# A change to a kernel

A Trainium2 kernel in raw Bass. Each change is traced through the code before it is run; then its result is given, and at the end why.

## The inputs

The reference program's inputs, by name, type and shape:

~~~text
L0_attn_x: float32 [4, 512, 128]
L0_attn_wq: float32 [1024, 128]
L0_attn_bq: float32 [1024]
L0_attn_wk: float32 [1024, 128]
L0_attn_bk: float32 [1024]
L0_attn_wv: float32 [1024, 128]
L0_attn_bv: float32 [1024]
L0_attn_wo: float32 [128, 1024]
L0_attn_bo: float32 [128]
L0_ffn_keys: float32 [16, 128]
L0_ffn_w1: float32 [16, 512, 128]
L0_ffn_b1: float32 [16, 512]
L0_ffn_w2: float32 [16, 128, 512]
L0_ffn_b2: float32 [16, 128]
L0_ffn_rw: float32 [16, 128]
L0_ffn_rb: float32 [16]
L0_c: float32 [4, 128]
L0_wmod: float32 [128, 768]
~~~

## The kernel

This version passes the check below. Parts that the changes do not touch are left out, as marked.

~~~python
import concourse.bass as bass
from concourse import mybir
from contextlib import ExitStack
B, S, E = 4, 512, 128
H, DH = 16, 64
HP = H * DH // 128
TOK = B * S
QT = S // 128
NX, F, TOPK = 16, 512, 4
FT = F // 128
UNITS = HP * B
STEPS = UNITS * QT
WS = 16.0
SCORE_SCALE = DH ** -0.5
INV = 256.0
# ... lines 16 to 18 left out
ROUND = float(3 * 2 ** 22)
PHASES = [17, 16, 46]
FROM = [0, 17, 33]
BLOCKS = sum(PHASES)
FIRST_HALF = FROM[2] + 47 - PHASES[0]
PAGES = S * B // 128
REGION = (PAGES + 1) * 128
# ... lines 26 to 32 stand in the diff
def slot_a(u, i):
    b, hp = divmod(u, HP)
    if i == 0:
# ... lines 36 to 84 left out
def adaln_block(nc, x, c_t, wmod, w_qkv, b_qk, bv_t, wo_t, bo_rows, keys_t, rw_t, rb_row, w12, b2,
                cos_sin, future, identity, tri, numbers, blank, dummies, out):
    f32, f16, bf16, u32 = mybir.dt.float32, mybir.dt.float16, mybir.dt.bfloat16, mybir.dt.uint32
    ALU = mybir.AluOpType
    ACT = mybir.ActivationFunctionType
    AX = mybir.AxisListType
    ds = bass.ds
    JOBS, JOB_AT, JOB_DONE = middle_counts()
    with ExitStack() as ctx:
        def sb(name, shape, dt=f32):
            return ctx.enter_context(nc.sbuf_tensor(name, shape, dt))
        def sem(name):
            return ctx.enter_context(nc.semaphore(name))
        b2_flat = nc.dram_tensor("b2_flat", (2, NX, E), f16).ap()
        xg = nc.dram_tensor("xg", (NX * REGION + PHASES[2] * 128, ROW // 2), u32).ap()
        xg_pages = xg.rearrange("(n p) e -> n p e", p=128)
        yk = nc.dram_tensor("yk", (ROWS + SPARE * 128, E), f32).ap()
# ... lines 102 to 112 left out
        def early(cols, dt=f32):
# ... lines 114 to 118 left out
        future_raw = early(128)
# ... lines 120 to 129 left out
        ident = sb("ident", [128, 128])
        ident_b = sb("ident_b", [128, 128], bf16)
        future_b = sb("future_b", [128, 128], bf16)
        rope = sb("rope", [128, 2, S])
        bqk = sb("bqk", [128, 2, HP])
# ... lines 135 to 149 left out
        back_row = tmp[:, 0, QT * TOPK * NX:QT * (TOPK + 1) * NX].rearrange("p (t x) -> p t x", t=QT)
# ... lines 151 to 162 left out
        ident_h = sb("ident_h", [128, 128], f16)
# ... lines 164 to 182 left out
        taken = sb("taken", [128, QT, NX], f16)
        taken_sum = sb("taken_sum", [128, NX], f16)
        prior = sb("prior", [128, B, NX], f16)
# ... lines 186 to 194 left out
        ceil_half = sb("ceil_half", [128, NX])
        done_by = sb("done_by", [128, 2, NX])
# ... lines 197 to 213 stand in the diff
        w1_all = [raw_wide[0][:, :], raw_wide[1][:, :], stage[:, :]]
        w1_now = [part[:, 0:F].bitcast(f16).rearrange("p (q f) -> p q f", q=2) for part in w1_all]
        b1_now = [part[:, F:REC1] for part in w1_all]
        w2_now = [rot_s[0], rot_s[1], p_sb[QT - 1][0], p_sb[QT - 1][1]]
        y_all = vo[1][:, :, :, :].rearrange("p g i d -> p (g i d)")
        y_sb = [y_all[:, n * E:(n + 1) * E] for n in range(YR)]
        ot_all = ot[:, :, :].rearrange("p n s -> p (n s)")
        g_f32 = [qk[:, n // 2, n % 2, :] for n in range(GR)]
# ... lines 222 to 224 left out
        bank = [ctx.enter_context(nc.psum_tensor(f"bank{n}", [128, 512], f32)) for n in range(2)]
# ... lines 226 to 229 left out
        ld_c, ld_wm, ld_k, ld_b, ld_bv = sem("ld_c"), sem("ld_wm"), sem("ld_k"), sem("ld_b"), sem("ld_bv")
        ld_wv, ld_wqk, ld_wo = sem("ld_wv"), sem("ld_wqk"), sem("ld_wo")
        ld_x = [sem(f"ld_x{b}") for b in range(B)]
        consts, cleared, bias_scaled, masks_here = (sem(n) for n in (
            "consts", "cleared", "bias_scaled", "masks_here"))
        silu_e, silu_v, mod_mm, mod_ev, wide_mm, wide_ev = (sem(n) for n in (
            "silu_e", "silu_v", "mod_mm", "mod_ev", "wide_mm", "wide_ev"))
        split_hi, split_lo, dve_own, pool_own = sem("split_hi"), sem("split_lo"), sem("dve_own"), sem("pool_own")
        ln_var, ln_rstd, ln_xn, ln_tr, ln_f32, ln_hi, ln_lo = (sem(n) for n in (
            "ln_var", "ln_rstd", "ln_xn", "ln_tr", "ln_f32", "ln_hi", "ln_lo"))
        v0_mm, v0_a, v0_v = sem("v0_mm"), sem("v0_a"), sem("v0_v")
        bv_here, gates_kept = sem("bv_here"), sem("gates_kept")
        mid_ready, mid_free = sem("mid_ready"), sem("mid_free")
        swapped = [sem(f"swapped{m}") for m in range(2)]
        sin_done, cos_done, rot_sum, qk_hi_done, qk_lo_done = (sem(n) for n in (
            "sin_done", "cos_done", "rot_sum", "qk_hi_done", "qk_lo_done"))
        score_mm, maxed, exp_done, pt_mm, pt_a, pt_b, pv_mm, o_inv, o_ev, inverted, inv_high = (sem(n) for n in (
            "score_mm", "maxed", "exp_done", "pt_mm", "pt_a", "pt_b", "pv_mm", "o_inv", "o_ev", "inverted", "inv_high"))
        fw_ld, fw_hi, fw_lo, fw2_ld = sem("fw_ld"), sem("fw_hi"), sem("fw_lo"), sem("fw2_ld")
        half_sum, gated, added = sem("half_sum"), sem("gated"), sem("added")
        tok_norm, tok_scaled, tok_ready, row_hi, row_lo = sem("tok_norm"), sem("tok_scaled"), sem("tok_ready"), sem("row_hi"), sem("row_lo")
        keys_done, shifted, top_exp, w4_ready, taken_ready, slots_ready, owner_ready, found_ready = (sem(n) for n in (
            "keys_done", "shifted", "top_exp", "w4_ready", "taken_ready", "slots_ready", "owner_ready", "found_ready"))
# ... lines 253 to 259 stand in the diff
        given = [sem(f"given{n}") for n in range(YR)]
        picked = [sem(f"picked{n}") for n in range(2 * QT)]
        fin, fin_pool, stored = [sem(f"fin{g}") for g in range(2)], sem("fin_pool"), sem("stored")
# ... lines 263 to 270 left out
        def early_parts_used(engine):
# ... lines 272 to 275 left out
            engine.wait_ge(masks_here, 3)
        block = ctx.enter_context(nc.Block())
        @block.sync
        def _(sp):
# ... lines 280 to 284 left out
            sp.dma_start(ident[:, :], identity).then_inc(ld_wm, 16)
            sp.dma_start(wm, wmod.rearrange("p (m e) -> p m e", m=6)).then_inc(ld_wm, 16)
            sp.dma_start(w_raw[:, 0:2048], w_qkv[:, 0:2048]).then_inc(ld_wqk, 16)
            sp.dma_start(rope[:, :, :], cos_sin).then_inc(ld_b, 16)
            sp.dma_start(bqk[:, :, :], b_qk).then_inc(ld_b, 16)
            sp.dma_start(w_raw[:, 2048:3072], w_qkv[:, 2048:3072]).then_inc(ld_wv, 16)
            sp.dma_start(future_raw, future).then_inc(ld_b, 16)
# ... lines 292 to 331 left out
            sp.wait_ge(o_ev, 3 * HP)
            sp.dma_start(b2_rows, b2_flat.rearrange("n x e -> (n x) e")).then_inc(b2_here, 16)
# ... lines 334 to 351 stand in the diff
            def load_rows(half, n):
                if n == 0:
                    for s in range(YR):
                        sp.wait_ge(given[s], 16 * len(range(s, (FIRST_HALF, BLOCKS)[half], YR)))
                if half and n < 2 * QT - BY_POOL:
                    sp.wait_ge(fin[0], n + 1)
                elif half:
                    sp.wait_ge(fin[0], n + 1)
                sp.dma_start(y_sel[n], yk[(half * 2 * QT + n) * 512:(half * 2 * QT + n + 1) * 512, :].rearrange("(p k) e -> p k e", k=TOPK)).then_inc(picked[n], 16)
# ... lines 361 to 384 left out
        def _(pe):
            mm = nc.tensor.matmul
            def three(dst, a_hi, a_lo, b_hi, b_lo):
                mm(dst, a_hi, b_hi, start=True, stop=False)
                mm(dst, a_hi, b_lo, start=False, stop=False)
                return mm(dst, a_lo, b_hi, start=False, stop=True)
# ... lines 391 to 396 left out
            pe.wait_ge(ld_wm, 32)
# ... lines 398 to 409 left out
            def project(u, m):
# ... lines 411 to 417 left out
                cols = slice(hp * 128, hp * 128 + 128)
                three(bank[0][:, :], w_hi[:, m, cols], w_lo[:, m, cols], h_hi(b), h_lo(b)).then_inc(mid_ready, 1)
            def v_product(b, k, dst):
                t, part = divmod(k, 2)
                toks = slice(t * 128, (t + 1) * 128)
                cols = slice(part * 512, part * 512 + 512)
                return three(dst, h_hi(b)[:, toks], h_lo(b)[:, toks], w_hi[:, 2, cols], w_lo[:, 2, cols])
            def first_values(k):
                if k == 0:
                    pe.wait_ge(split_lo, 3)
                if 2 <= k < 6:
                    pe.wait_ge(wide_ev, k - 1)
                if k == 1:
                    pe.wait_ge(ln_f32, 1)
                if k == 7:
                    pe.wait_ge(v0_a, 1)
                v_product(0, k, bank[(7, 5, 1, 2, 3, 4, 6, 7)[k]][:, :]).then_inc(v0_mm, 1)
# ... lines 435 to 440 left out
            def job_on_pe(job):
# ... lines 442 to 472 left out
                elif kind == "wo":
                    b, part = job[1:]
                    heads = range(part * 4, part * 4 + 4)
                    pe.wait_ge(o_ev, b * HP + part * 4 + 4)
# ... lines 477 to 508 left out
            def scores(u, i):
# ... lines 510 to 512 left out
                if g >= 2:
                    pe.wait_ge(exp_done, 2 * g - 2)
                elif g == 0:
                    pe.wait_ge(v0_a, 4)
                    pe.wait_ge(v0_v, 4)
                    pe.wait_ge(masks_here, 3)
# ... lines 519 to 526 left out
            def transposes(g):
                i = g % QT
                for a in range(2):
                    pe.wait_ge(exp_done, g * 2 + a + 1)
# ... lines 531 to 538 left out
            def values(u):
                b, hp = divmod(u, HP)
                pe.wait_ge(pt_a, (u + 1) * QT)
                pe.wait_ge(pt_b, copies_by_dve((u + 1) * QT))
                if u:
                    pe.wait_ge(o_ev, u)
# ... lines 545 to 547 left out
                    pe.wait_ge(mid_free, JOB_DONE[("v", b, 7)])
                for j in range(QT):
                    for a in range(2):
# ... lines 551 to 561 stand in the diff
                    cols = slice(f * 128, (f + 1) * 128)
                    last = three(bank[4 + J % 3][:, cols], w1_now[J % W1R][:, 0, cols], w1_now[J % W1R][:, 1, cols],
                                 xt[J % XT][:, 0, :], xt[J % XT][:, 1, :])
                last.then_inc(up_mm, 1)
            def down(J):
                if J >= 2:
                    pe.wait_ge(y_ev, J - 1)
                else:
                    pe.wait_ge((pt_a, pt_b)[J], (STEPS, copies_by_dve(STEPS))[J])
                if J in FROM:
                    pe.wait_ge(mid_free, JOB_DONE[("table", FROM.index(J))])
                if J == 0:
                    pe.wait_ge(b2_here, 16)
                pe.wait_ge(gelu_done, J * FT + FT)
                dst = bank[2 + J % 2][:, 0:E]
                mm(dst, hot[:, J:J + 1].broadcast_to([2 * NX, 128]), b2_rows, start=True, stop=False)
                for f in range(FT):
                    cols = slice(f * 128, (f + 1) * 128)
                    last = mm(dst, g_f32[J % GR][:, cols], w2_now[J % W2R][:, cols], start=False, stop=f == FT - 1)
                last.then_inc(down_mm, 1)
            for g in range(STEPS + QT):
                u, i = divmod(g, QT)
                if u < UNITS:
                    scores(u, i)
                    if slot_a(u, i):
# ... lines 587 to 594 stand in the diff
                    transposes(g - LAG)
# ... lines 596 to 608 stand in the diff
            act.wait_ge(ld_c, 16)
            A(c_tmp[:, :], c_col[:, :], ACT.Exp, scale=-1.0).then_inc(silu_e, 1)
            def split_qkv(m):
                act.wait_ge((ld_wqk, ld_wqk, ld_wv)[m], 16)
                A(w_hi[:, m, :], w_raw[:, m * 1024:(m + 1) * 1024], ACT.Copy, scale=WS).then_inc(split_hi, 1)
            def ln_round(b):
# ... lines 615 to 618 left out
                A(h_hi(b), h_f32, ACT.Copy).then_inc(ln_hi, 1)
            def unscale(u, m):
# ... lines 621 to 623 left out
                elif n == 0:
                    act.wait_ge(bias_scaled, 1)
                act.wait_ge(mid_ready, JOB_AT[("qk"[m], u)])
                A(raw[m][:, :], bank[0][:, :], ACT.Identity, bias=bqk[:, m, u % HP:u % HP + 1],
                  scale=(-SCORE_SCALE / WS, 1.0 / WS)[m]).then_inc(mid_free, 1)
            def v_out(b, k, src):
                t, part = divmod(k, 2)
                return vo[b % 2][:, part * 4:part * 4 + 4, t, :], src.rearrange("p (g d) -> p g d", g=4)
# ... lines 632 to 639 stand in the diff
                A(gate[:, :, :], bank[1 + n][:, :].rearrange("p (b e) -> p b e", b=B), ACT.Copy).then_inc(wide_ev, 1)
            def first_values(k):
                act.wait_ge(v0_mm, k + 1)
                dst, src = v_out(0, k, bank[(7, 5, 1, 2, 3, 4, 6, 7)[k]][:, :])
                A(dst, src, ACT.Copy, scale=1.0 / WS).then_inc(v0_a, 1)
            act.wait_ge(consts, 1)
            act.wait_ge(wide_mm, 4)
            A(scale_b[:, :, :], bank[3][:, :].rearrange("p (b e) -> p b e", b=B), ACT.Identity, bias=ones[:, 0:1]).then_inc(wide_ev, 1)
            A(shift_b[:, :, :], bank[4][:, :].rearrange("p (b e) -> p b e", b=B), ACT.Copy).then_inc(wide_ev, 1)
            first_values(0)
            first_values(2)
            unscale(1, 0)
            first_values(4)
            unscale(1, 1)
            first_values(6)
            def exps(u, i):
# ... lines 656 to 659 left out
                for a in range(2):
                    k = 2 * i + a
                    A(p_sb[i][a][:, 0:n], pair[i % 2][:, a, 0:n], ACT.Exp, bias=row_max[u % 2][:, k:k + 1], scale=-1.0,
                      accum_out=row_sum[u % 2][:, k:k + 1]).then_inc(exp_done, 1)
            def evacuate(g):
                i = g % QT
                act.wait_ge(pt_mm, g * 2 + (2 if i == 0 else 1))
                if i == 0:
                    A(pt_all[:, :, 0, :], turned[:, :, 0:128], ACT.Copy).then_inc(pt_a, 1)
                    return
                A(pt_sb[0][:, i:4 * i + 1:3, :], bank[2][:, 0:(i + 1) * 128].rearrange("p (j k) -> p j k", k=128), ACT.Copy).then_inc(pt_a, 1)
            def job_on_act(job):
# ... lines 672 to 674 left out
                elif kind == "n":
                    act.wait_ge(mid_ready, JOB_AT[job])
                    A(ot[:, job[1] % 4, :], bank[0][:, :], ACT.Copy).then_inc(mid_free, 1)
                elif kind == "v" and job[2] < 5:
                    act.wait_ge(mid_ready, JOB_AT[job])
                    dst, src = v_out(job[1], job[2], bank[0][:, :])
                    A(dst, src, ACT.Copy, scale=1.0 / WS).then_inc(mid_free, 1)
                elif kind == "ln2":
                    act.wait_ge(mid_ready, JOB_AT[job])
                    act.wait_ge(ln_lo, min(B, job[1] + 3))
                    A(h_f32, bank[0][:, :], ACT.Copy).then_inc(mid_free, 1)
                    A(mid[:, :], bank[0][:, :], ACT.Square).then_inc(mid_free, 1)
            def row_round(b):
                act.wait_ge(tok_ready, b + 1)
                A(rows_of(b)[:, :, 0:E], tok_f32, ACT.Copy).then_inc(row_hi, 1)
            def top_exps(b):
                act.wait_ge(shifted, b + 1)
                A(w4[:, b, :, :], w4[:, b, :, :], ACT.Exp).then_inc(top_exp, 1)
            def expert_high(e):
# ... lines 694 to 696 left out
                A(fw[:, e, 0:F], stage[:, 0:F], ACT.Copy, scale=WS).then_inc(fw_hi, 1)
            def gelu(J):
                if J == 0:
                    act.wait_ge(score_mm, STEPS)
                if J >= GR:
                    act.wait_ge(down_mm, J - GR + 1)
                act.wait_ge(up_mm, J + 1)
                for f in range(FT):
# ... lines 705 to 718 stand in the diff
                job = slot_a(u, i) if u < UNITS else ("n", UNITS - 2) if i == 1 else None
                if job:
                    job_on_act(job)
                if i % 2 and u < UNITS:
                    exps(u, i)
                if 0 <= g - LAG < STEPS:
# ... lines 725 to 730 stand in the diff
                    expert_high(u // 2)
                if b + 1 < B and hp == 1 and i == 1:
                    ln_round(b + 1)
                if b == 0 and hp == 6 and i == 0:
                    act.wait_ge(ld_k, 16 * 6)
                    A(b2_hl[:, 0, :], b2_raw[:, :], ACT.Copy, scale=WS).then_inc(b2_hi_done, 1)
# ... lines 737 to 742 left out
            for J in range(BLOCKS + FLAG):
                if J in TAIL:
# ... lines 745 to 750 stand in the diff
                    row_round(B - 1)
                if J == 14:
                    top_exps(B - 1)
        @block.vector
        def _(dve):
# ... lines 756 to 780 left out
            def normalise(ln, b):
                dve.wait_ge(ln_rstd, LN_AT[(ln, b)])
                for t in range(QT):
                    last = v.tensor_scalar(tok_f32[:, t, :], x_tok[:, b * QT + t, :], mv[:, t, 0:1], rstd[:, t:t + 1],
                                           ALU.subtract, ALU.mult)
                last.then_inc((ln_xn, tok_norm)[ln - 1], 1)
            def modulate(b, src):
                v.tensor_scalar(h_f32, src, mod_t[:, 1, b:b + 1], mod_t[:, 0, b:b + 1], ALU.mult, ALU.add).then_inc(ln_f32, 1)
            def qkv_low(m):
                dve.wait_ge(split_hi, m + 1)
                v.scalar_tensor_tensor(w_lo[:, m, :], w_raw[:, m * 1024:(m + 1) * 1024], WS, w_hi[:, m, :],
# ... lines 792 to 797 stand in the diff
            dve.wait_ge(mod_ev, 1)
            step(v.tensor_scalar_add(mod_t[:, 1, :], mod_t[:, 1, :], 1.0))
            dve.wait_ge(ln_tr, 1)
            modulate(0, bank[5][:, :])
# ... lines 802 to 808 stand in the diff
            def v_out(b, k, src):
                t, part = divmod(k, 2)
                return vo[b % 2][:, part * 4:part * 4 + 4, t, :], src.rearrange("p (g d) -> p g d", g=4)
            def first_values(k):
# ... lines 813 to 829 stand in the diff
            first_values(7)
            v.memset(minus[:, :], -1.0).then_inc(consts, 1)
            v.memset(ones_h[:, :], 1.0).then_inc(consts, 1)
            def take_max(u, i):
                dve.wait_ge(score_mm, u * QT + i + 1)
                v.tensor_reduce(row_max[u % 2][:, 2 * i:2 * i + 2], pair[i % 2][:, :, 0:(i + 1) * 128],
                                axis=AX.X, op=ALU.min).then_inc(maxed, 1)
# ... lines 837 to 842 left out
            def invert(u):
                dve.wait_ge(exp_done, u * 8 + 8)
# ... lines 845 to 847 left out
            def keep_size(n, part):
# ... lines 849 to 855 left out
                else:
                    v.scalar_tensor_tensor(gate, sign, -1.0, gate, ALU.add, ALU.mult).then_inc(gates_kept, 1)
            def job_on_dve(job):
                kind = job[0]
                if kind == "n":
                    dve.wait_ge(mid_free, JOB_DONE[job])
                    dve.wait_ge(pv_mm, job[1] + 1)
                    v.tensor_tensor(ot[:, job[1] % 4, :], bank[1][:, :], ot[:, job[1] % 4, :], ALU.mult).then_inc(o_ev, 1)
                elif kind == "v":
                    t, part = divmod(job[2], 2)
                    dve.wait_ge(mid_ready, JOB_AT[job])
                    v.tensor_scalar(vo[job[1] % 2][:, part * 4:part * 4 + 4, t, :], bank[0][:, :].rearrange("p (g d) -> p g d", g=4),
                                    1.0 / WS, None, ALU.mult).then_inc(mid_free, 1)
                elif kind == "ln1":
                    dve.wait_ge(mid_ready, JOB_AT[job])
                    v.tensor_scalar(h_f32, bank[0][:, :], mod_t[:, 1, job[1]:job[1] + 1], mod_t[:, 0, job[1]:job[1] + 1],
                                    ALU.mult, ALU.add).then_inc(mid_free, 1)
# ... lines 873 to 894 left out
            def choose(b, part):
# ... lines 896 to 911 left out
                else:
                    with nc.allow_low_precision(reason="sums of at most 16 ones are exact"):
                        v.tensor_reduce(taken[:, :, :], onehot[:, :, :, :].rearrange("p t k x -> p t x k"),
                                        axis=AX.X, op=ALU.add).then_inc(taken_own, 1)
                        dve.wait_ge(taken_own, b + 1)
                        sums = v.tensor_reduce((taken_sum[:, :] if b else prior[:, 0, :]), taken[:, :, :].rearrange("p t x -> p x t"),
                                               axis=AX.X, op=ALU.add)
# ... lines 919 to 922 left out
            def weights_of(b, part):
# ... lines 924 to 926 left out
                pairs = rows_of(b)[:, :, 2 * E:ROW]
                if part == 0:
# ... lines 929 to 931 left out
                    step(v.tensor_tensor(w4[:, b, :, :], w4[:, b, :, :], w4_sum[:, :].unsqueeze(2).broadcast_to([128, QT, TOPK]),
                                         ALU.mult))
                elif part == 1:
                    dve.wait_ge(row_lo, b + 1)
                    step(v.tensor_tensor(spread[:, :, :, :], hot_now, w4[:, b, :, :].unsqueeze(3).broadcast_to(each), ALU.mult))
                    step(v.tensor_reduce(pairs.bitcast(f32).rearrange("p t (x two) -> p t x two", two=2)[:, :, :, 1],
                                         spread[:, :, :, :].rearrange("p t k x -> p t x k"), axis=AX.X, op=ALU.add))
# ... lines 939 to 945 stand in the diff
                if b:
                    step(v.tensor_copy(count[:, b, :], bank[0][:, QT * NX:(QT + 1) * NX]))
# ... lines 948 to 952 left out
            def slots_of(b, part):
                each = [128, QT, TOPK, NX]
                if part == 0:
                    step(v.tensor_tensor(onehot[:, :, :, :], onehot[:, :, :, :],
                                         rank[:, :, :].unsqueeze(2).broadcast_to(each), ALU.mult))
# ... lines 958 to 964 left out
            def plan(phase, part):
# ... lines 966 to 995 left out
                elif part == 2:
                    step(v.tensor_scalar(grid[:, 0:wide], upto[:, 0:wide], place, None, ALU.is_le))
                    step(v.tensor_tensor(first[:, 0:wide], base[:, 1:wide + 1], base[:, 0:wide], ALU.subtract))
                    step(v.tensor_tensor(first[:, 0:wide], first[:, 0:wide], grid[:, 0:wide], ALU.mult))
# ... lines 1000 to 1002 left out
                    step(v.tensor_tensor(grid[:, 0:wide], grid[:, 0:wide], ups, ALU.mult))
                    v.reduce_sum(found[:, 0:1], grid[:, 0:wide], AX.X).then_inc(found_ready, 1)
            def take_table(phase):
                n, j = PHASES[phase], FROM[phase]
                at_16 = num[0:2 * NX, 5 * NX + QT * TOPK + 1:5 * NX + QT * TOPK + 2]
# ... lines 1008 to 1014 stand in the diff
                    dve.wait_ge(ld_bv, 32)
                    v.tensor_copy(bv_wide, bv_col[:, :].unsqueeze(2).broadcast_to([128, HP, 128])).then_inc(bv_here, 1)
                if hp == 1 and i == 0:
                    dve.wait_ge(ld_k, 16 * 6)
                    v.scalar_tensor_tensor(k_w[:, :], k_t[:, :], 2.0, rw_sb[:, :], ALU.mult, ALU.add).then_inc(keys_done, 1)
                    v.scalar_tensor_tensor(k_neg[:, :], k_t[:, :], -1.0, k_t[:, :], ALU.mult, ALU.mult).then_inc(keys_done, 1)
# ... lines 1021 to 1026 left out
                if hp == 7 and i == 0:
                    dve.wait_ge(b2_hi_done, 1)
                    v.scalar_tensor_tensor(b2_hl[:, 1, :], b2_raw[:, :], WS, b2_hl[:, 0, :], ALU.mult, ALU.subtract).then_inc(b2_split, 1)
            def follow(b, hp, i):
# ... lines 1031 to 1045 left out
                elif at == (6, 2):
                    weights_of(b, 1)
                elif at == (6, 3):
                    weights_of(b, 2)
                elif at in ((7, 0), (7, 1)):
# ... lines 1051 to 1053 left out
            def place_expert(J):
                if J == 0:
                    dve.wait_ge(fw_lo, NX)
                    dve.wait_ge(fw2_ld, 16 * NX)
                    dve.wait_ge(rot_sum, 2 * UNITS)
# ... lines 1059 to 1065 stand in the diff
                v.tensor_copy(w1_all[J % W1R], records[:, ds(e, 1), 0:REC1].squeeze(1))
# ... lines 1067 to 1072 stand in the diff
                if u < UNITS:
                    take_max(u, i)
                job = slot_a(u, i) if u < UNITS else ("n", UNITS - 2) if i == 1 else None
# ... lines 1076 to 1079 left out
                if 0 <= g - LAG < STEPS:
                    evacuate(g - LAG)
                if b and u < UNITS and (hp, i) == (2, 3):
                    dve.wait_ge(added, b)
# ... lines 1084 to 1089 stand in the diff
                    e = u // 2
                    dve.wait_ge(fw_hi, e + 1)
                    v.scalar_tensor_tensor(fw[:, e, F:2 * F], stage[:, 0:F], WS, fw[:, e, 0:F], ALU.mult, ALU.subtract).then_inc(fw_lo, 1)
# ... lines 1093 to 1109 left out
            def add_up(half, n):
# ... lines 1111 to 1114 left out
                step(v.tensor_reduce(total, y_sel[n].rearrange("p k e -> p e k"), axis=AX.X, op=ALU.add))
                step(v.tensor_tensor(total, total, gate_b[:, t // QT, :], ALU.mult))
                v.tensor_tensor(x_tok[:, t, :], x_tok[:, t, :], total, ALU.add).then_inc(fin[half], 1)
# ... lines 1118 to 1123 stand in the diff
                if J == 5:
                    job_on_dve(TAIL[4])
# ... lines 1126 to 1161 left out
        def _(pool):
# ... lines 1163 to 1172 left out
            def rotated(u, m):
                n = 2 * u + m
                pool.wait_ge(swapped[m], 32 * (u + 1))
                g.tensor_tensor(raw[m][:, :], raw[m][:, :], rope[:, 0, :], ALU.mult).then_inc(cos_done, 1)
# ... lines 1177 to 1181 left out
            def inverse_parts(u):
# ... lines 1183 to 1185 left out
                g.tensor_scalar(inv_parts[:, 0, :], row_inv[:, :], INV, None, ALU.mult).then_inc(inv_high, 1)
                pool.wait_ge(inv_high, 2 * u + 1)
                g.tensor_scalar(row_inv[:, :], row_inv[:, :], INV, None, ALU.mult).then_inc(inv_high, 1)
# ... lines 1189 to 1194 left out
            def add_attention(b):
# ... lines 1196 to 1199 left out
                g.tensor_tensor(part, part, gate_a[:, b, :].unsqueeze(1).broadcast_to(every), ALU.mult).then_inc(gated, 1)
                pool.wait_ge(gated, b + 1)
                g.tensor_tensor(tiles, tiles, part, ALU.add).then_inc(added, 1)
            def scale_tokens(b):
                pool.wait_ge(wide_ev, 4)
                pool.wait_ge(tok_norm, b + 1)
                g.tensor_tensor(tok_f32, tok_f32, scale_b[:, b, :].unsqueeze(1).broadcast_to(every), ALU.mult).then_inc(tok_scaled, 1)
# ... lines 1207 to 1211 left out
            def send(b, tile, k):
# ... lines 1213 to 1216 left out
                g.indirect_dma_start(out=xg, out_offset=bass.IndirectOffsetOnAxis(ap=slot[:, b, tile, k:k + 1], axis=0),
                                     in_=hb_words[:, b, tile * (ROW // 2):(tile + 1) * (ROW // 2)], in_offset=None).then_inc(scattered[b], 16)
            def sends(b, some):
# ... lines 1220 to 1228 stand in the diff
                total, two = tmp[:, 0, 0:E], tmp[:, 1, 0:2 * E].rearrange("p (k e) -> p k e", k=2)
                pool.wait_ge(picked[n], 32)
                step(g.tensor_tensor(two, y_sel[n][:, 0:2, :], y_sel[n][:, 2:4, :], ALU.add))
                step(g.tensor_tensor(total, two[:, 0, :], two[:, 1, :], ALU.add))
                step(g.tensor_tensor(total, total, gate_b[:, t // QT, :], ALU.mult))
                g.tensor_tensor(x_tok[:, t, :], x_tok[:, t, :], total, ALU.add).then_inc(fin_pool, 1)
            rsqrt(1, 0)
            pool.wait_ge(ld_b, 48)
# ... lines 1237 to 1239 left out
            for u in range(UNITS):
                b, hp = divmod(u, HP)
# ... lines 1242 to 1278 left out
def kernel(**inputs):
# ... lines 1280 to 1286 left out
    laid = {
# ... lines 1288 to 1294 left out
        "bo_rows": np.broadcast_to(arr("L0_attn_bo"), (128, E)),
        "keys_t": arr("L0_ffn_keys").T,
        "rw_t": arr("L0_ffn_rw").T,
        "rb_row": arr("L0_ffn_rb").reshape(1, NX),
        "w12": np.concatenate([
            arr("L0_ffn_w1").transpose(0, 2, 1),
            arr("L0_ffn_b1").reshape(NX, FT, 128).transpose(0, 2, 1),
            arr("L0_ffn_w2").transpose(0, 2, 1).reshape(NX, FT, 128, E).transpose(0, 2, 1, 3).reshape(NX, 128, FT * E)], axis=2),
        "b2": arr("L0_ffn_b2"),
        "tri": np.triu(np.ones((128, 128), np.float16), 1),
        "numbers": np.concatenate([
            np.broadcast_to(np.concatenate([np.arange(NX), np.arange(NX) * REGION, np.arange(NX) * (PAGES + 1)]), (128, 3 * NX)),
            np.arange(S * TOPK).reshape(QT, 128, TOPK).transpose(1, 0, 2).reshape(128, -1),
# ... lines 1308 to 1316 stand in the diff
    angle = np.concatenate([freqs, freqs], axis=1).astype(np.float64).T
    sign = np.where(np.arange(DH) % 2 == 0, -1.0, 1.0)[:, None]
    table = np.stack([np.cos(angle), np.sin(angle) * sign], axis=1)
    laid["cos_sin"] = np.concatenate([table, table], axis=0).astype(np.float32)
    query, key = np.arange(128)[:, None], np.arange(128)[None, :]
    laid["future"] = np.where(key > query, -NEG, 0.0).astype(np.float32)
    laid["identity"] = np.eye(128, dtype=np.float32)
    nc = bacc.Bacc("TRN2", target_bir_lowering=False, num_devices=1)
    arrays, aps = {}, {}
    for name, a in laid.items():
        a = np.ascontiguousarray(a)
# ... lines 1328 to 1333 left out
~~~

## The check

Each version is built for the chip and then run in the instruction-level simulator with its race detector on. The run must end, and the outputs must be finite and agree with the reference within bounds. A version can fail by a data race, a semaphore race, a deadlock, NaN or inf, wrong values, a read of memory that it has not written, or a refusal by the build. The simulator fills memory that was never written with NaN and refuses most reads of bytes that still belong to an earlier tile.

## Change 1, to the kernel above

~~~diff
--- before.py
+++ after.py
@@ -26,7 +26,7 @@
 SPARE = NX + PHASES[2]
 ROWS = B * S * TOPK
 PT_BLOCKS = 3 * (QT - 1) + QT
-XT, YR, GR, W1R, W2R = 16, 32, 4, 3, 4
+RX, XT, YR, GR, W1R, W2R = 12, 4, 32, 4, 3, 4
 ROW = 2 * E + 4 * NX
 REC1, REC = F + FT, 2 * F + FT
 FLAG = 2
@@ -197,17 +197,18 @@
         found = sb("found", [128, 2])
         slot_f = sb("slot_f", [128, QT, TOPK])
         slot = sb("slot", [128, B, QT, TOPK], u32)
-        owner = sb("owner", [1, 3, BLOCKS], u32)
+        owner = sb("owner", [1, 2, BLOCKS], u32)
         fill_at = sb("fill_at", [1, NX], u32)
         hot = sb("hot", [2 * NX, BLOCKS], f16)
-        back = sb("back", [128, BLOCKS, 2], u32)
-        gate_of = back[:, :, :].bitcast(f32)
+        pair_of = sb("pair_of", [128, BLOCKS + 1, 2])
+        row_of = sb("row_of", [128, BLOCKS + 1], u32)
         end = [0]
         def late(cols, dt=f32):
             words = cols if dt == f32 else cols // 2
             part = vo[0][:, :, :, :].rearrange("p g i d -> p (g i d)")[:, end[0]:end[0] + words]
             end[0] += words
             return part if dt == f32 else part.bitcast(dt)
+        rows_in = [late(ROW, f16) for _ in range(RX)]
         xt = [late(2 * E, f16).rearrange("p (h t) -> p h t", h=2) for _ in range(XT)]
         b2_rows = late(E, f16)[0:2 * NX, :]
         assert end[0] <= HP * QT * 128
@@ -253,7 +254,8 @@
         fill_ready, filled, taken_own = sem("fill_ready"), sem("filled"), sem("taken_own")
         b2_hi_done, b2_split, b2_out, b2_here = sem("b2_hi_done"), sem("b2_split"), sem("b2_out"), sem("b2_here")
         scattered = [sem(f"scattered{b}") for b in range(B)]
-        ld_xt = [sem(f"ld_xt{n}") for n in range(XT)]
+        ld_rows = [sem(f"ld_rows{n}") for n in range(RX)]
+        tr_mm, xt_a, xt_v, pair_here, row_here = sem("tr_mm"), sem("xt_a"), sem("xt_v"), sem("pair_here"), sem("row_here")
         up_mm, gelu_done, down_mm, y_ev = (sem(n) for n in (
             "up_mm", "gelu_done", "down_mm", "y_ev"))
         expert_here, y_pool = sem("expert_here"), sem("y_pool")
@@ -334,18 +336,17 @@
             def load_tile(J):
                 for phase in range(3):
                     if J == FROM[phase]:
-                        sp.wait_ge(owner_ready, 3 * phase + 3)
+                        sp.wait_ge(owner_ready, 2 * phase + 2)
                         for b in ((0, 1), (2,), (3,))[phase]:
                             sp.wait_ge(scattered[b], 16 * QT * TOPK)
                 if J == FROM[2]:
                     sp.wait_ge(filled, 16 * NX)
                     sp.wait_ge(cleared, 16 * 8)
-                if J >= XT:
-                    sp.wait_ge(up_mm, J - XT + 1)
+                if J >= RX:
+                    sp.wait_ge(tr_mm, J - RX + 1)
+                    sp.wait_ge(pair_here, J - RX + 1)
                 page = sp.value_load(owner[0:1, 1, J:J + 1], min_val=0, max_val=NX * (PAGES + 1) + PHASES[2] - 1)
-                sp.dma_start_transpose(out=xt[J % XT], in_=xg_pages[ds(page, 1), :, 0:E].squeeze(0).bitcast(f16)).then_inc(ld_xt[J % XT], 16)
-                pair_at = sp.value_load(owner[0:1, 2, J:J + 1], min_val=E // 2, max_val=E // 2 + NX - 1)
-                sp.dma_start(back[:, J, :], xg_pages[ds(page, 1), :, :].squeeze(0).rearrange("p (c two) -> p c two", two=2)[:, ds(pair_at, 1), :].squeeze(1)).then_inc(ld_xt[J % XT], 16)
+                sp.dma_start(rows_in[J % RX].bitcast(u32), xg_pages[ds(page, 1), :, :].squeeze(0)).then_inc(ld_rows[J % RX], 16)
             def fill(e):
                 row = sp.value_load(fill_at[0:1, e:e + 1], min_val=0, max_val=NX * REGION - 128)
                 sp.dma_start(xg[ds(row, 128), :], blank).then_inc(filled, 16)
@@ -551,11 +552,19 @@
                         last = mm(bank[1][a * 64:a * 64 + 64, j * 128:S], vo[b % 2][:, hp, j, a * 64:a * 64 + 64],
                                   pt_sb[a][:, 4 * j:3 * j + QT, :], start=j == 0, stop=j == QT - 1, skip_group_check=True)
                 last.then_inc(pv_mm, 1)
+            def turn(J):
+                pe.wait_ge(ld_rows[J % RX], 16 * (J // RX + 1))
+                if J >= 2:
+                    pe.wait_ge((xt_a, xt_v)[J % 2], J // 2)
+                else:
+                    pe.wait_ge(exp_done, 2 * STEPS)
+                for h in range(2):
+                    last = mm(bank[7][:, (J % 2 * 2 + h) * E:(J % 2 * 2 + h + 1) * E], rows_in[J % RX][:, h * E:(h + 1) * E], ident_h[:, :],
+                              start=True, stop=True, skip_group_check=True)
+                last.then_inc(tr_mm, 1)
             def up(J):
-                if J == 0:
-                    pe.wait_ge(exp_done, 2 * STEPS)
                 pe.wait_ge(expert_here, J + 1)
-                pe.wait_ge(ld_xt[J % XT], 32 * (J // XT + 1))
+                pe.wait_ge((xt_a, xt_v)[J % 2], J // 2 + 1)
                 if J >= 3:
                     pe.wait_ge(gelu_done, (J - 2) * FT)
                 for f in range(FT):
@@ -587,8 +596,9 @@
                         job_on_pe(slot_a(u, i))
                 elif i == 1:
                     job_on_pe(("n", UNITS - 2))
-                elif i == 3:
-                    up(1)
+                if g == STEPS + 3:
+                    up(0)
+                    turn(2)
                 if i == 3 and u:
                     values(u - 1)
                 if 0 <= g - LAG < STEPS:
@@ -596,13 +606,17 @@
                 if u < UNITS and slot_b(u, i):
                     job_on_pe(slot_b(u, i))
                 if g == STEPS + 2:
-                    up(0)
-            for J in range(2, BLOCKS + FLAG):
+                    turn(0)
+                    turn(1)
+            for J in range(1, BLOCKS + FLAG):
                 if J in TAIL:
                     job_on_pe(TAIL[J])
                 if J < BLOCKS:
                     up(J)
-                down(J - FLAG)
+                if J + 2 < BLOCKS:
+                    turn(J + 2)
+                if J >= FLAG:
+                    down(J - FLAG)
         @block.scalar
         def _(act):
             A = nc.scalar.activation
@@ -632,8 +646,8 @@
             ln_round(0)
             split_qkv(0)
             split_qkv(1)
+            split_qkv(2)
             unscale(0, 0)
-            split_qkv(2)
             unscale(0, 1)
             act.wait_ge(wide_mm, 2)
             for n, gate in enumerate((gate_a, gate_b)):
@@ -705,14 +719,21 @@
                     cols = slice(f * 128, (f + 1) * 128)
                     A(g_f32[J % GR][:, cols], bank[4 + J % 3][:, cols], ACT.Gelu, bias=b1_now[J % W1R][:, f:f + 1],
                       scale=1.0 / WS).then_inc(gelu_done, 1)
+            def take_turned(J):
+                act.wait_ge(tr_mm, J + 1)
+                if J >= XT:
+                    act.wait_ge(up_mm, J - XT + 1)
+                elif J == 0:
+                    act.wait_ge(o_ev, 3 * HP)
+                A(xt[J % XT], bank[7][:, 0:2 * E].rearrange("p (h t) -> p h t", h=2), ACT.Copy, scale=INV).then_inc(xt_a, 1)
             def output_rows(J):
                 act.wait_ge(down_mm, J + 1)
-                act.wait_ge(ld_xt[J % XT], 32 * (J // XT + 1))
+                act.wait_ge(pair_here, J + 1)
                 if J >= YR:
                     act.wait_ge(given[J % YR], 16 * (J // YR))
                 elif J == 0:
                     act.wait_ge(pv_mm, UNITS)
-                A(y_sb[J % YR], bank[2 + J % 2][:, 0:E], ACT.Copy, scale=gate_of[:, J, 1:2]).then_inc(y_ev, 1)
+                A(y_sb[J % YR], bank[2 + J % 2][:, 0:E], ACT.Copy, scale=pair_of[:, J, 1:2]).then_inc(y_ev, 1)
             for g in range(STEPS + QT):
                 u, i = divmod(g, QT)
                 b, hp = divmod(u, HP)
@@ -725,6 +746,8 @@
                     evacuate(g - LAG)
                 if i % 2 == 0 and u < UNITS:
                     exps(u, i)
+                if g == STEPS + 2:
+                    take_turned(0)
                 if u >= UNITS:
                     continue
                 if i == 3 and u % 2 == 0:
@@ -745,6 +768,8 @@
                     job_on_act(TAIL[J])
                 if J < BLOCKS:
                     gelu(J)
+                if J + 2 < BLOCKS and J % 2 == 0:
+                    take_turned(J + 2)
                 if J >= FLAG:
                     output_rows(J - FLAG)
                 if J == 11:
@@ -792,6 +817,9 @@
                                        ALU.mult, ALU.subtract).then_inc(split_lo, 1)
             dve.wait_ge(ld_x[0], 16)
             statistics(0)
+            dve.wait_ge(ld_wm, 32)
+            v.tensor_copy(ident_b[:, :], ident[:, :]).then_inc(masks_here, 1)
+            v.tensor_scalar(ident_h[:, :], ident[:, :], 1.0 / INV, None, ALU.mult).then_inc(masks_here, 1)
             normalise(1, 0)
             dve.wait_ge(mod_mm, 1)
             v.tensor_copy(mod_t[:, :, :], bank[0][:, 0:2 * B].rearrange("p (m b) -> p m b", m=2)).then_inc(mod_ev, 1)
@@ -802,7 +830,10 @@
             qkv_low(0)
             dve.wait_ge(ln_hi, 1)
             v.tensor_tensor(h_lo(0), h_f32, h_hi(0), ALU.subtract).then_inc(ln_lo, 1)
+            dve.wait_ge(ld_b, 48)
+            v.tensor_scalar(bqk[:, 0, :], bqk[:, 0, :], -SCORE_SCALE, None, ALU.mult).then_inc(bias_scaled, 1)
             qkv_low(1)
+            qkv_low(2)
             def sine(u, m):
                 dve.wait_ge(swapped[m], 32 * (u + 1))
                 v.tensor_tensor(rot_s[m][:, :], rot_s[m][:, :], rope[:, 1, :], ALU.mult).then_inc(sin_done, 1)
@@ -813,17 +844,11 @@
                 dve.wait_ge(v0_mm, k + 1)
                 dst, src = v_out(0, k, bank[(7, 5, 1, 2, 3, 4, 6, 7)[k]][:, :])
                 v.tensor_scalar(dst, src, 1.0 / WS, None, ALU.mult).then_inc(v0_v, 1)
-            dve.wait_ge(ld_wm, 32)
-            dve.wait_ge(ld_b, 48)
-            v.tensor_scalar(bqk[:, 0, :], bqk[:, 0, :], -SCORE_SCALE, None, ALU.mult).then_inc(bias_scaled, 1)
+            v.tensor_copy(future_b[:, :], future_raw).then_inc(masks_here, 1)
             sine(0, 0)
-            qkv_low(2)
+            first_values(1)
             sine(0, 1)
-            first_values(1)
             first_values(3)
-            v.tensor_copy(ident_b[:, :], ident[:, :]).then_inc(masks_here, 1)
-            v.tensor_copy(future_b[:, :], future_raw).then_inc(masks_here, 1)
-            v.tensor_scalar(ident_h[:, :], ident[:, :], 1.0 / INV, None, ALU.mult).then_inc(masks_here, 1)
             sine(1, 0)
             first_values(5)
             sine(1, 1)
@@ -939,7 +964,7 @@
                 else:
                     step(v.tensor_tensor(spread[:, :, :, :], hot_now, own_row.unsqueeze(3).broadcast_to(each), ALU.mult))
                     step(v.tensor_reduce(back_row[:, :, :], spread[:, :, :, :].rearrange("p t k x -> p t x k"), axis=AX.X, op=ALU.add))
-                    v.tensor_scalar_add(pairs.bitcast(u32).rearrange("p t (x two) -> p t x two", two=2)[:, :, :, 0], back_row[:, :, :],
+                    v.tensor_scalar_add(pairs.bitcast(f32).rearrange("p t (x two) -> p t x two", two=2)[:, :, :, 0], back_row[:, :, :],
                                         float(b * S * TOPK)).then_inc(w4_ready, 1)
             def ranks(b):
                 dve.wait_ge(mid_ready, JOB_AT[("count", b)])
@@ -1008,7 +1033,6 @@
                 dve.wait_ge(mid_ready, JOB_AT[("table", phase)])
                 v.tensor_copy(owner[0:1, 0, j:j + n], bank[0][0:1, 0:n]).then_inc(owner_ready, 1)
                 v.tensor_copy(owner[0:1, 1, j:j + n], bank[0][0:1, 64:64 + n]).then_inc(owner_ready, 1)
-                v.tensor_scalar_add(owner[0:1, 2, j:j + n], bank[0][0:1, 0:n], float(E // 2)).then_inc(owner_ready, 1)
                 v.tensor_scalar(hot[:, j:j + n], bank[0][0:2 * NX, 0:n], at_16, 1.0 / WS, ALU.is_equal, ALU.mult).then_inc(mid_free, 1)
             def prepare(hp, i):
                 if hp == 0 and i == 3:
@@ -1059,7 +1083,7 @@
                 if J == 2:
                     dve.wait_ge(pt_mm, 2 * STEPS)
                 if J in FROM:
-                    dve.wait_ge(owner_ready, 3 * FROM.index(J) + 3)
+                    dve.wait_ge(owner_ready, 2 * FROM.index(J) + 2)
                 e = dve.value_load(owner[0:1, 0, J:J + 1], min_val=0, max_val=NX - 1)
                 if J >= W1R:
                     dve.wait_ge(gelu_done, (J - W1R + 1) * FT)
@@ -1067,6 +1091,18 @@
                 if J >= W2R:
                     dve.wait_ge(down_mm, J - W2R + 1)
                 v.tensor_copy(w2_now[J % W2R][:, :], records[:, ds(e, 1), REC1:REC].squeeze(1)).then_inc(expert_here, 1)
+                dve.wait_ge(ld_rows[J % RX], 16 * (J // RX + 1))
+                v.tensor_copy(pair_of[:, J, :], rows_in[J % RX][:, 2 * E:ROW].bitcast(f32).rearrange("p (x two) -> p x two", two=2)[:, ds(e, 1), :].squeeze(1)).then_inc(pair_here, 1)
+                if J % 2 or J == BLOCKS - 1:
+                    dve.wait_ge(pair_here, J + 1)
+                    v.tensor_copy(row_of[:, J // 2 * 2:J + 1], pair_of[:, J // 2 * 2:J + 1, 0]).then_inc(row_here, 1)
+            def take_turned(J):
+                dve.wait_ge(tr_mm, J + 1)
+                if J >= XT:
+                    dve.wait_ge(up_mm, J - XT + 1)
+                elif J == 1:
+                    dve.wait_ge(o_ev, 3 * HP)
+                v.tensor_scalar(xt[J % XT], bank[7][:, 2 * E:4 * E].rearrange("p (h t) -> p h t", h=2), INV, None, ALU.mult).then_inc(xt_v, 1)
             for g in range(STEPS + QT):
                 u, i = divmod(g, QT)
                 b, hp = divmod(u, HP)
@@ -1084,6 +1120,8 @@
                     statistics(b - 1)
                 if g in (STEPS, STEPS + 1):
                     place_expert(g - STEPS)
+                if g == STEPS + 2:
+                    take_turned(1)
                 if u >= UNITS:
                     continue
                 if i == 2 and u % 2 == 1:
@@ -1118,6 +1156,8 @@
             for J in range(2, BLOCKS + 1):
                 if J < BLOCKS:
                     place_expert(J)
+                if J < BLOCKS and J % 2:
+                    take_turned(J)
                 last = B - 1
                 if J == 3:
                     job_on_dve(TAIL[2])
@@ -1220,9 +1260,9 @@
                 for n in some:
                     send(b, n // TOPK, n % TOPK)
             def give(J):
-                pool.wait_ge(ld_xt[J % XT], 32 * (J // XT + 1))
+                pool.wait_ge(row_here, J // 2 + 1)
                 pool.wait_ge(y_ev, J + 1)
-                g.indirect_dma_start(out=yk, out_offset=bass.IndirectOffsetOnAxis(ap=back[:, J, 0:1], axis=0),
+                g.indirect_dma_start(out=yk, out_offset=bass.IndirectOffsetOnAxis(ap=row_of[:, J:J + 1], axis=0),
                                      in_=y_sb[J % YR], in_offset=None).then_inc(given[J % YR], 16)
             def add_up(n):
                 t = 2 * QT + n
@@ -1308,9 +1348,9 @@
             np.broadcast_to(np.concatenate([np.ones(NX - 1), [1 - NX], np.ones(NX - 1), [0]]), (128, 2 * NX)),
             np.arange(128)[:, None], np.arange(128)[:, None] % NX], axis=1).astype(np.float32),
         "blank": np.concatenate([np.zeros((128, E)), np.stack([ROWS + np.arange(NX)[None, :] * 128 + np.arange(128)[:, None],
-                                                              np.zeros((128, NX))], axis=2).reshape(128, 2 * NX)], axis=1).astype(np.uint32),
+                                                              np.zeros((128, NX))], axis=2).reshape(128, 2 * NX)], axis=1).astype(np.float32).view(np.uint32),
         "dummies": np.concatenate([np.zeros((PHASES[2] * 128, E + 2 * NX - 2)), ROWS + NX * 128 + np.arange(PHASES[2] * 128)[:, None],
-                                   np.zeros((PHASES[2] * 128, 1))], axis=1).astype(np.uint32),
+                                   np.zeros((PHASES[2] * 128, 1))], axis=1).astype(np.float32).view(np.uint32),
     }
     theta = np.float64(10000.0) ** (np.arange(0, DH, 2) / DH)
     freqs = np.arange(S, dtype=np.float32)[:, None] * (np.float32(1.0) / theta.astype(np.float32))[None, :]
~~~

### Trace

1. Hunks in order.
- Constants: `RX=12`, `XT` 16→4.
- Buffers: `owner` has 2 rows, `back` becomes `pair_of` (f32) and `row_of` (u32), `rows_in` is laid in vo[0].
- Semaphores: `ld_xt` goes; `ld_rows`, `tr_mm`, `xt_a`, `xt_v`, `pair_here`, `row_here` come.
- SP: one plain page load replaces the transposing load and the pair load.
- PE: `turn` writes bank 7; `up` waits on `xt_a`/`xt_v`; the schedule runs turns two blocks ahead.
- ACT: `split_qkv(2)` moves earlier, `take_turned` handles even J, and `output_rows` uses `pair_of`.
- DVE: masks, bias and `qkv_low(2)` move; return rows are written as f32; `place_expert` copies pairs; `take_turned` handles odd J.
- Pool `give` uses `row_of`. Host `blank` and `dummies` become f32 bits.

2. Space in vo[0]. The limit is HP*QT*128 = 8*4*128 = 4096 words. `rows_in` takes 12*160 = 1920, `xt` 4*128 = 512 and `b2_rows` 64, which makes 2496. The assertion `end[0] <= HP * QT * 128` holds.

3. Does the transpose give the right numbers? `ident_h` is the identity times 1/256 in f16. The product is rows.T/256 in fp32, and both readers scale by `INV` = 256. The scale is a power of two, so the f16 halves return intact. Each `turn` matmul takes two f16 operands of 128x128 and writes 128 columns, inside bank 7. The two halves per J are columns 0:256 for even J and 256:512 for odd J. Every group is a single matmul with `start=True`, so clearing the bank's written-bits loses no open partial sum.

4. Could NaN now spread, since NaN times zero is NaN? The moved columns are 0:256 f16, which are words 0:128. In `blank` and `dummies` those words are zero, and phase 2 waits for `filled` and `cleared`. The pair words are outside the matmul operand. The lines that map slots to pages are left out, but the old load also consumed every row of each page.

5. Pair data. `weights_of` now writes the row as f32, below 2^24, and the weight beside it as f32. The slice `rows_in[...][:, 2*E:ROW]` is 64 f16 = 32 f32 = 16 pairs, and `ds(e, 1)` picks one. `row_of` converts f32 to u32 exactly. For J=1 it copies columns 0:2 and `row_here` = 1; `give(0)` and `give(1)` wait for 1. For J=78, the last of 79 blocks, it copies 78:79 and `row_here` = 40, while `give(78)` waits for 78//2+1 = 40. The copy first waits `pair_here >= J + 1`, so the same-engine read is ordered. The dummy's row number sits at word E+2*NX-2, which is pair 15, as before.

6. Reuse of `rows_in`. Load 12 waits `tr_mm >= 1` and `pair_here >= 1`, the two readers of slot 0. Load 78 waits for 67 of each, so block 66 is released. The per-slot count for J=12 is 32, which matches the second load. Whether SP must do other work after load 12 and before attention ends stands in left-out lines; this cannot be settled from the page.

7. Reuse of `xt`. `take_turned(4)` waits `up_mm >= 1` and `take_turned(5)` waits `up_mm >= 2`. Slots 0 and 1 first wait `o_ev >= 24`, when batch 2 has finished with vo[0]; slots 2 and 3 come later on the same queues. `up(J)` waits for J//2+1 on its own parity: for J=5, `xt_v >= 3` means takes 1, 3 and 5.

8. Does the new order deadlock? At STEPS+2, PE issues `turn(0)` and `turn(1)`; ACT and DVE take them. At STEPS+3, `up(0)` needs `expert_here` 1 from DVE at STEPS, and `turn(2)` needs `xt_a` 1. In the loop at J=1, PE runs `up(1)` then `turn(3)` with `xt_v >= 1`. At J=2, `up(2)` needs `xt_a >= 2`, given by ACT after `gelu(0)`. DVE's `place_expert(4)` needs `down_mm >= 1`, which `down(0)` supplies at PE's J=2. A middle trip, J=20: `turn(22)` needs `take_turned(20)`, done by ACT after `gelu(18)`. The last turn is 78, at J=76. No cycle appears among the printed waits.

9. Prologue. `ident_b` and `ident_h` wait `ld_wm >= 32`. The bias and `future_b` come after `ld_b >= 48`, whose loads SP issues without a DVE dependency in the printed lines. `qkv_low(2)` waits `split_hi >= 3`, and ACT has moved its third split ahead of `unscale(0, 0)`. The last `masks_here` still follows `qkv_low(2)`. `first_values(1)` needs `v0_mm` 2; its printed PE waits involve `split_lo` and `ln_f32`, both satisfied earlier.

10. Who uses bank 7 at the same time? Against old users, `turn(0)` and `turn(1)` wait `exp_done >= 2*STEPS`. Then `turn(0)` ends with `tr_mm` = 1, which allows ACT to read `bank[7][:, 0:2 * E]`. `turn(1)` has only the `exp_done` and `ld_rows[1]` waits, so PE writes columns 256:512 while ACT reads 0:256 of the same bank, over the same 128 partitions. Nothing orders that pair.

11. Does a later wait close it? For J=2, `pe.wait_ge((xt_a, xt_v)[J % 2], J // 2)` is `xt_a >= 1`: it covers ACT's take 0, not DVE's take 1. PE can write 0:256 while DVE reads 256:512. For J=3 the wait is `xt_v >= 1`, and ACT may still be on take 2. ACT's take 0 and DVE's take 1 may also read together, since `tr_mm` = 2 leaves both free. The columns are disjoint, so no byte is contested. However, the Trainium skill's PSUM page says that any two different engines on one bank and quadrant collide even at disjoint columns, reads against reads included, and that ordering must be by bank and quadrant.

12. Is the bank shared like this elsewhere? The printed evacuations keep one engine per bank: ACT's copy of both turned parts first waits `g * 2 + 2`, while later copies take bank 2 on ACT. `up` rotates over banks 4, 5 and 6 behind `gelu_done`, and `down` over 2 and 3 behind `y_ev`. This does not excuse bank 7; the new sharing is the first with unordered engines in the printed code.

13. Weighing. Values, counts, space and slot reuse hold. The left-out SP schedule leaves a small hang risk. The fault found is the unordered use of bank 7, met first by `turn(1)` against ACT's `take_turned(0)` and repeated on every block. The forecast is a PSUM bank conflict reported as a data race; the doubt is whether the detector judges by bank or only by bytes.

Verdict before the run: it fails with a data race (chance of passing: 42 in 100).

### Result

The version failed with a data race.

~~~text
PsumBankConflict: PSUM bank conflict (core 0): Activation READ(pair1) and the earlier PE WRITE(pair1) both use PSUM bank 7, partitions 0-31, and nothing orders them: the earlier instruction is PE instruction #2399 and engine Activation is only synchronized with PE instructions through #2397.
Prior Instruction I-5324 :  PE Matmult out=[dt.float32@pair1_set+896:[[1024, 128], [1, 128]]] in=[dt.float16@ident_h_set:[[128, 128], [1, 128]], dt.float16@vo0_set+448:[[8192, 128], [1, 128]]] start_tensor_calc=True stop_tensor_calc=True tile_size=(128, 128) tile_position=(0, 0)  update:S[tr_mm]++1
Current Instruction I-8596 : ACT Activation wait:S[o_ev]>=24 out=[dt.float16@vo0_set+3840:[[8192, 128], [1, 256]]] in=[dt.float32@pair1_set+512:[[1024, 128], [1, 256]], 0, 256, 0] func=ActivationFunctionType.Copy  update:S[xt_a]++1
~~~

## Trying a fix

Steps 10 and 11 found it: I-5324 is turn(1) writing columns 256:512 (+896 is its second half, h = 1), and I-8596 is `take_turned(0)` reading bank 7 from pair1+512, ordered only through #2397. Each parity needs its own bank; running `up` over banks 4 and 5 frees bank 6.

~~~diff
--- before.py
+++ after.py
@@ -560,5 +560,5 @@
                     pe.wait_ge(exp_done, 2 * STEPS)
                 for h in range(2):
-                    last = mm(bank[7][:, (J % 2 * 2 + h) * E:(J % 2 * 2 + h + 1) * E], rows_in[J % RX][:, h * E:(h + 1) * E], ident_h[:, :],
+                    last = mm(bank[6 + J % 2][:, h * E:(h + 1) * E], rows_in[J % RX][:, h * E:(h + 1) * E], ident_h[:, :],
                               start=True, stop=True, skip_group_check=True)
                 last.then_inc(tr_mm, 1)
@@ -566,9 +566,9 @@
                 pe.wait_ge(expert_here, J + 1)
                 pe.wait_ge((xt_a, xt_v)[J % 2], J // 2 + 1)
-                if J >= 3:
-                    pe.wait_ge(gelu_done, (J - 2) * FT)
+                if J >= 2:
+                    pe.wait_ge(gelu_done, (J - 1) * FT)
                 for f in range(FT):
                     cols = slice(f * 128, (f + 1) * 128)
-                    last = three(bank[4 + J % 3][:, cols], w1_now[J % W1R][:, 0, cols], w1_now[J % W1R][:, 1, cols],
+                    last = three(bank[4 + J % 2][:, cols], w1_now[J % W1R][:, 0, cols], w1_now[J % W1R][:, 1, cols],
                                  xt[J % XT][:, 0, :], xt[J % XT][:, 1, :])
                 last.then_inc(up_mm, 1)
@@ -718,5 +718,5 @@
                 for f in range(FT):
                     cols = slice(f * 128, (f + 1) * 128)
-                    A(g_f32[J % GR][:, cols], bank[4 + J % 3][:, cols], ACT.Gelu, bias=b1_now[J % W1R][:, f:f + 1],
+                    A(g_f32[J % GR][:, cols], bank[4 + J % 2][:, cols], ACT.Gelu, bias=b1_now[J % W1R][:, f:f + 1],
                       scale=1.0 / WS).then_inc(gelu_done, 1)
             def take_turned(J):
@@ -726,5 +726,5 @@
                 elif J == 0:
                     act.wait_ge(o_ev, 3 * HP)
-                A(xt[J % XT], bank[7][:, 0:2 * E].rearrange("p (h t) -> p h t", h=2), ACT.Copy, scale=INV).then_inc(xt_a, 1)
+                A(xt[J % XT], bank[6][:, 0:2 * E].rearrange("p (h t) -> p h t", h=2), ACT.Copy, scale=INV).then_inc(xt_a, 1)
             def output_rows(J):
                 act.wait_ge(down_mm, J + 1)
@@ -1103,5 +1103,5 @@
                 elif J == 1:
                     dve.wait_ge(o_ev, 3 * HP)
-                v.tensor_scalar(xt[J % XT], bank[7][:, 2 * E:4 * E].rearrange("p (h t) -> p h t", h=2), INV, None, ALU.mult).then_inc(xt_v, 1)
+                v.tensor_scalar(xt[J % XT], bank[7][:, 0:2 * E].rearrange("p (h t) -> p h t", h=2), INV, None, ALU.mult).then_inc(xt_v, 1)
             for g in range(STEPS + QT):
                 u, i = divmod(g, QT)
~~~

Even turns now meet only ACT in bank 6 and odd turns only DVE in bank 7; the existing same-parity waits and `tr_mm` order each pair. `up(J)` reuses a bank after `gelu(J - 2)`, whose count is (J - 1) * FT. ACT reaches that gelu without needing `up(J)` in the printed order, so no new cycle appears. The risk is a left-out job using bank 6 late, or a second fault that the first report hid. Chance of passing: 80 in 100.

The patched version passed the check.

The run confirms that one bank per parity, with the existing `xt_a`, `xt_v` and `tr_mm` waits, orders turns and takes; the patched version was not run on a chip. The patch cures the fault. It gives up the third `up` bank: `up(J)` now waits for `gelu(J - 2)` instead of `gelu(J - 3)`. "Each parity needs its own bank" is too strong: both parities could stay in bank 7 if `turn(J)` waited for take J - 1, since take J already waits for `turn(J)`; that is untested.

## Why change 1 failed

The Trainium skill's PSUM page has the rule: two engines on one bank and quadrant must be ordered, even at disjoint columns. By that page a real overlap would raise `PSUM_COLLISION` and can return wrong data, so a chip run is at risk (not run). Before the change, `dma_start_transpose` filled `xt` without PSUM, so no printed expert block used bank 7.

The trace in hindsight. The forecast was right. Step 10 decided it, naming the exact pair; step 11 carried it to later blocks.

Step 12 is false in "The printed evacuations keep one engine per bank". ACT's `unscale` and the DVE "v" job both read `bank[0]`, and `pair[i % 2]` is read by DVE in `take_max` and by ACT in `exps`. Step 12's claim that bank 7 is the first unordered sharing fits the result.

The doubt in step 13, bank or bytes, is settled: the detector judges by bank. Step 6's possible SP hang rested on left-out lines; the patched version leaves that code unchanged and ran to its end.

To carry over. When a change lets different engines use one PSUM bank, even at disjoint columns, check every pair of their accesses by bank and quadrant, reads against reads included, because a semaphore raised for one part of the bank does not by itself order the use of another part.
